# A change to a kernel

A Trainium2 kernel in Tile for eight cores. Each change is traced through the code before it is run; then its result is given, and at the end why.

## The inputs

From the reference program:

~~~python
kernel_name = 'mk_seq_preln_d1_jaxref_r4_5cbb7b'
_drawn_inputs = setup_float32
def setup_float32(seed: int=0):
    np.random.seed(seed)
    _w = jnp.asarray
    def _L0_attn_setup():
        import jax, jax.numpy as jnp
        import numpy as np
        B, S, E = (2, 1024, 256)
        H = 16
        W = 64
        def _chunk3(x):
            prev = jnp.pad(x[:, :-1], ((0, 0), (1, 0), (0, 0), (0, 0), (0, 0)))
            nxt = jnp.pad(x[:, 1:], ((0, 0), (0, 1), (0, 0), (0, 0), (0, 0)))
            return jnp.stack([prev, x, nxt], axis=-1)
        key = jax.random.key(0)
        ks = jax.random.split(key, 4)
        hs = jax.random.normal(ks[0], (B, S, E), jnp.float32)
        def lin(k):
            kw, kb = jax.random.split(k)
            return (jax.random.normal(kw, (E, E), jnp.float32) * 0.02, jax.random.normal(kb, (E,), jnp.float32) * 0.02)
        Wq, bq = lin(ks[1])
        Wk, bk = lin(ks[2])
        Wv, bv = lin(ks[3])
        return {'hidden_states': hs, 'Wq': Wq, 'bq': bq, 'Wk': Wk, 'bk': bk, 'Wv': Wv, 'bv': bv}
    _L0_attn_in = _L0_attn_setup()
    def _L0_ffn_setup():
        import jax, jax.numpy as jnp
        import numpy as np
        D = 256
        H = 1024
        E = 8
        TOPK = 2
        CAP_F = 1.25
        key = jax.random.key(0)
        ks = jax.random.split(key, 6)
        sc = 0.02
        return {'x': jax.random.normal(ks[0], (4, 512, D), jnp.float32), 'Wg': jax.random.normal(ks[1], (D, E), jnp.float32) * sc, 'bg': jnp.zeros((E,), jnp.float32), 'W1': jax.random.normal(ks[2], (E, D, H), jnp.float32) * sc, 'W2': jax.random.normal(ks[3], (E, D, H), jnp.float32) * sc, 'W3': jax.random.normal(ks[4], (E, H, D), jnp.float32) * sc}
    _L0_ffn_in = _L0_ffn_setup()
    _d = {'L0_attn_hidden_states': _L0_attn_in['hidden_states'], 'L0_attn_Wq': _L0_attn_in['Wq'], 'L0_attn_bq': _L0_attn_in['bq'], 'L0_attn_Wk': _L0_attn_in['Wk'], 'L0_attn_bk': _L0_attn_in['bk'], 'L0_attn_Wv': _L0_attn_in['Wv'], 'L0_attn_bv': _L0_attn_in['bv'], 'L0_ffn_Wg': _L0_ffn_in['Wg'], 'L0_ffn_bg': _L0_ffn_in['bg'], 'L0_ffn_W1': _L0_ffn_in['W1'], 'L0_ffn_W2': _L0_ffn_in['W2'], 'L0_ffn_W3': _L0_ffn_in['W3']}
    _x0 = _d['L0_attn_hidden_states']
    _d['L0_attn_hidden_states'] = jax.random.normal(jax.random.fold_in(jax.random.key(0), 1), (32, 512, 256), dtype=_x0.dtype)
    del _x0
    return _d
def setup_float32(seed=0):
    import zlib
    import numpy as np
    out = dict(_drawn_inputs(seed))
    spreads = {'L0_ffn_bg': (0.0, 0.749)}
    factors = {'L0_attn_Wq': 8.0,
     'L0_attn_bq': 8.0,
     'L0_attn_Wk': 8.0,
     'L0_attn_bk': 200.0,
     'L0_attn_bv': 2.787,
     'L0_ffn_Wg': 3.457,
     'L0_ffn_W1': 3.033,
     'L0_ffn_W2': 3.0,
     'L0_ffn_W3': 2.999}
    for name, (base, spread) in spreads.items():
        noise = np.random.default_rng([zlib.crc32(name.encode()), seed]).standard_normal(out[name].shape)
        drawn = base * np.exp(spread * noise) if base else spread * noise
        out[name] = jnp.asarray(drawn.astype(out[name].dtype))
    for name, factor in factors.items():
        out[name] = (out[name] * factor).astype(out[name].dtype)
    return out
def setup_inputs():
    return {k: jnp.asarray(v).astype(jnp.bfloat16) for k, v in setup_float32(0).items()}
~~~

## The kernel

This version passes the check below. Parts that the changes do not touch are left out, as marked.

~~~python
from contextlib import ExitStack
from itertools import chain
import concourse.bass as bass
import concourse.tile as tile
from concourse import mybir
from concourse.libnrt import PhysicalAddress, logical_to_physical_core_id
from concourse.masks import make_identity
from concourse.replica_groups import get_dma_mask_from_physical
from concourse.kernels.custom_comms.mesh import (
    tile_mesh_alltoall_device,
)
BF = mybir.dt.bfloat16
F16 = mybir.dt.float16
F32 = mybir.dt.float32
I32 = mybir.dt.int32
U32 = mybir.dt.uint32
ALU = mybir.AluOpType
ACTF = mybir.ActivationFunctionType
AX = mybir.AxisListType
NSTEP = 4
NE = 8
CAP = 2560
EPS = 1e-5
T1 = 2
PHASES = ((0, 1), (1, T1))
NPASS = -(-(18 - 1 - T1) // T1)
HALF = 1024
VS = 4096
RW = 304
BIG = 65536.0
DEN_LO = 1e-20
DEN_HI = 1e30
REDO = 32
GROUPS = [list(range(8))]
def input_shard_spec():
    return {}
def bc(ap, shape):
    return ap.to_broadcast(shape)
class K:
    def __init__(self, tc, ins, outs):
        self.tc = tc
        self.nc = tc.nc
        self.ins = ins
        self.out = outs[0]
    def consts(self, pool, psum):
        nc, ins = self.nc, self.ins
        self.ident = pool.tile([128, 128], F16, name="ident")
        make_identity(nc, self.ident[:])
        self.identb = identb = pool.tile([128, 128], BF, name="identb")
        make_identity(nc, identb[:])
        ones = pool.tile([128, 128], F16, name="ones")
        nc.vector.memset(ones[:], 1.0)
        self.ones = ones
        self.c128 = pool.tile([128, 128], F16, name="c128")
        nc.vector.memset(self.c128[:], 1.0 / 128)
        def mask(name, pattern, base, cm, op):
            m = pool.tile([128, 128], F16, name=name)
            nc.gpsimd.affine_select(m[:], ones[:], pattern, op, 0.0, base=base, channel_multiplier=cm)
            return m
        self.tri_incl = mask("tri_incl", [[1, 128]], 0, -1, ALU.is_ge)
        tri_strict = mask("tri_strict", [[1, 128]], 0, -1, ALU.is_gt)
        lt16 = mask("lt16", [[16, 8], [0, 16]], -1, -1, ALU.is_ge)
        le16b = pool.tile([128, 128], F16, name="le16b")
        nc.gpsimd.affine_select(
            le16b[:], ones[:], [[16, 8], [0, 16]], ALU.is_ge, 0.0, base=15, channel_multiplier=-1
        )
        self.m_lt = lt16
        self.m_le = le16b
        self.m_eq = pool.tile([128, 128], F16, name="m_eq")
        nc.vector.tensor_copy(self.m_eq[:], tri_strict[:])
        self.m_all0 = pool.tile([128, 128], F16, name="m_all0")
        p0 = pool.tile([128, 1], F32, name="p0")
        self.p0 = p0
        pi = pool.tile([128, 1], I32, name="pi")
        nc.gpsimd.iota(pi[:], [[0, 1]], base=0, channel_multiplier=1)
        pb = pool.tile([128, 1], I32, name="pb")
        nc.vector.tensor_single_scalar(pb[:], pi[:], 15, ALU.bitwise_and)
        nc.vector.tensor_single_scalar(p0[:], pb[:], 0.0, ALU.is_equal)
        nc.vector.tensor_scalar(self.m_all0[:], ones[:], p0[:], None, ALU.mult)
        self.m_pre = pool.tile([128, 128], F16, name="m_pre")
        nc.vector.tensor_scalar(self.m_pre[:], lt16[:], p0[:], None, ALU.mult)
        po = pool.tile([128, 1], I32, name="po")
        nc.vector.tensor_single_scalar(po[:], pi[:], 16, ALU.bitwise_and)
        modd = pool.tile([128, 1], F32, name="modd")
        nc.vector.tensor_single_scalar(modd[:], po[:], 0.0, ALU.not_equal)
        meven = pool.tile([128, 1], F32, name="meven")
        nc.vector.tensor_single_scalar(meven[:], po[:], 0.0, ALU.is_equal)
        self.modd, self.meven = modd, meven
        self.iota8 = pool.tile([128, 8], U32, name="iota8")
        nc.gpsimd.iota(self.iota8[:], [[1, 8]], base=0, channel_multiplier=0)
        nc.vector.tensor_single_scalar(self.base_loc[:], self.iota8[:], float(VS), ALU.mult)
        self.floor1 = pool.tile([128, 8], F32, name="floor1")
        nc.vector.tensor_single_scalar(self.floor1[:], self.base_loc[:], 128.0, ALU.add)
        i128 = pool.tile([128, 128], I32, name="i128")
        nc.gpsimd.iota(i128[:], [[1, 128]], base=0, channel_multiplier=0)
        self.iota128 = pool.tile([128, 128], F16, name="iota128")
        nc.vector.tensor_copy(self.iota128[:], i128[:])
        ih = pool.tile([128, 8, 3], I32, name="ih")
        nc.gpsimd.iota(ih[:], [[VS // 128, 8], [1, 3]], base=0, channel_multiplier=0)
        self.hlist = pool.tile([128, 24], F16, name="hlist")
        self.hlist0 = pool.tile([128, 24], F16, name="hlist0")
        nc.gpsimd.tensor_copy(self.hlist0[:], ih[:].rearrange("p a b -> p (a b)"))
        nc.gpsimd.tensor_copy(self.hlist[:], self.hlist0[:])
        ni = pool.tile([128, 16], I32, name="ni")
        nc.gpsimd.iota(ni[:], [[512, 4], [16, 4]], base=0, channel_multiplier=1)
        p48 = pool.tile([128, 1], I32, name="p48")
        nc.vector.tensor_single_scalar(p48[:], pi[:], 4, ALU.arith_shift_right)
        p48f = pool.tile([128, 1], F32, name="p48f")
        nc.vector.tensor_single_scalar(p48f[:], p48[:], 48.0, ALU.mult)
        self.nidx = pool.tile([128, 16], F32, name="nidx")
        nc.vector.tensor_scalar(self.nidx[:], ni[:], p48f[:], None, ALU.add)
        self.trash = [pool.tile([128, 1], F32, name=f"trash{ph}") for ph in range(2)]
        for ph in range(2):
            nc.vector.tensor_single_scalar(self.trash[ph][:], pi[:], float(HALF * (ph + 1)), ALU.add)
        self.mhalf = pool.tile([128, 4], F32, name="mhalf")
        nc.gpsimd.memset(self.mhalf[:], -0.5)
        cnt = pool.tile([128, 2], I32, name="cnt")
        nc.gpsimd.iota(cnt[:, 0:1], [[0, 1]], base=0, channel_multiplier=1)
        nc.gpsimd.iota(cnt[:, 1:2], [[0, 1]], base=127, channel_multiplier=-1)
        cf = pool.tile([128, 2], F32, name="cf")
        nc.vector.tensor_copy(cf[:], cnt[:])
        ge1 = pool.tile([128, 2], F32, name="ge1")
        nc.vector.tensor_single_scalar(ge1[:], cf[:], 63.5, ALU.is_lt)
        z1 = pool.tile([128, 2], F32, name="z1")
        nc.vector.tensor_single_scalar(z1[:], cf[:], 0.5, ALU.is_gt)
        nc.vector.tensor_mul(ge1[:], ge1[:], z1[:])
        nc.vector.tensor_mul(cf[:], cf[:], ge1[:])
# ... lines 128 to 130 left out
        for i, nm in enumerate(["Wq", "Wk", "Wv"]):
            w = pool.tile([128, 2, 256], BF, name="wld", bufs=2)
            nc.scalar.dma_start(w[:], ins["L0_attn_" + nm][:, :].rearrange("(t p) d -> p t d", p=128))
            ps = psum.tile([128, 2, 256], BF, name="tp", tag="tp")
            for t in range(2):
                for k in range(2):
                    nc.tensor.transpose(
                        ps[:, k, t * 128:(t + 1) * 128], w[:, t, k * 128:(k + 1) * 128], identb[:]
                    )
            o = pool.tile([128, 2, 256], BF, name="wT" + nm)
            if i == 0:
                nc.vector.tensor_single_scalar(o[:], ps[:], 0.25, ALU.mult)
            else:
                nc.vector.tensor_copy(o[:], ps[:])
            wT.append(o)
        self.WqT, self.WkT, self.WvT = wT
        bq16 = pool.tile([128, 2], BF, name="bq16")
# ... lines 148 to 150 left out
        self.bq = pool.tile([128, 2], F32, name="bq")
        nc.vector.tensor_single_scalar(self.bq[:], bq16[:], 0.25, ALU.mult)
        bk16 = pool.tile([128, 2], BF, name="bk16")
# ... lines 154 to 156 left out
        bk32 = pool.tile([128, 2], F32, name="bk32")
        nc.vector.tensor_single_scalar(bk32[:], bk16[:], -1.0, ALU.mult)
        hm = pool.tile([128, 8], F32, name="hm")
        nc.gpsimd.memset(hm[:], 1.0)
        hm2 = pool.tile([128, 8], F32, name="hm2")
        nc.gpsimd.affine_select(hm2[:], hm[:], [[-16, 8]], ALU.is_ge, 0.0, base=0, channel_multiplier=1)
        hm3 = pool.tile([128, 8], F32, name="hm3")
        nc.gpsimd.affine_select(hm3[:], hm2[:], [[16, 8]], ALU.is_ge, 0.0, base=15, channel_multiplier=-1)
        self.BKn = pool.tile([128, 2, 8], F16, name="BKn")
        for g in range(2):
            nc.vector.tensor_scalar(self.BKn[:, g, :], hm3[:], bk32[:, g:g + 1], None, ALU.mult)
        self.bv = pool.tile([128, 256], BF, name="bv")
        nc.scalar.dma_start(self.bv[:], ins["L0_attn_bv"][:].unsqueeze(0).to_broadcast([128, 256]))
        self.bg = pool.tile([128, 8], BF, name="bg")
        nc.scalar.dma_start(self.bg[:], ins["L0_ffn_bg"][:].unsqueeze(0).to_broadcast([128, 8]))
        self.Wg = pool.tile([128, 2, 8], BF, name="Wg")
        nc.scalar.dma_start(self.Wg[:], ins["L0_ffn_Wg"][:, :].rearrange("(k p) e -> p k e", p=128))
    def load_weights(self, pool, es):
        nc, ins = self.nc, self.ins
        for e in es:
            w1 = pool.tile([128, 2, 1024], BF, name=f"W1_{e}", bufs=1)
            nc.sync.dma_start(w1[:], ins["L0_ffn_W1"][e].rearrange("(k p) h -> p k h", p=128))
            w2 = pool.tile([128, 2, 1024], BF, name=f"W2_{e}", bufs=1)
            nc.sync.dma_start(w2[:], ins["L0_ffn_W2"][e].rearrange("(k p) h -> p k h", p=128))
            w3 = pool.tile([128, 8, 256], BF, name=f"W3_{e}", bufs=1)
            nc.sync.dma_start(w3[:], ins["L0_ffn_W3"][e].rearrange("(k p) d -> p k d", p=128))
            self.W1.append(w1)
            self.W2.append(w2)
            self.W3.append(w3)
    def rstd(self, pool, mv, tag):
        nc = self.nc
        ve = pool.tile([128, 4], F32, name="ve", tag=tag + "ve")
        nc.vector.tensor_single_scalar(ve[:], mv[:, :, 1], EPS, ALU.add)
        r = pool.tile([128, 4], F32, name="rs", tag=tag + "rs")
        nc.gpsimd.tensor_tensor(r[:], ve[:], self.mhalf[:], ALU.pow)
        nb = pool.tile([128, 4], F32, name="nb", tag=tag + "nb")
        nc.gpsimd.tensor_tensor(nb[:], mv[:, :, 0], r[:], ALU.mult)
        nc.gpsimd.tensor_scalar(nb[:], nb[:], -1.0, None, ALU.mult)
        return ve, r, nb
    def load_x(self, j):
        nc = self.nc
        x = self.ins["L0_attn_hidden_states"]
        xt = self.apool.tile([128, 4, 256], BF, name=f"xt{j}", bufs=1)
        nc.sync.dma_start(
            xt[:], x[bass.ds(self.pid + 8 * j, 1), :, :].rearrange("b (t p) d -> p (b t) d", p=128)
        )
        self.xt.append(xt)
    def norm1(self, j):
        nc, pool = self.nc, self.apool
        xt = self.xt[j]
        st = pool.tile([128, 4, 6], F32, name="st")
        mv = pool.tile([128, 4, 2], F32, name="mv")
# ... lines 209 to 217 left out
        xh = pool.tile([128, 4, 256], F16, name=f"xh{j % 3}", bufs=1)
        self.xh.append(xh)
        for t in range(4):
            nc.gpsimd.tensor_scalar(
                xh[:, t, :], xt[:, t, :], rs[:, t:t + 1], nb[:, t:t + 1], ALU.mult, ALU.add
            )
        yield
        yield
    def front(self, j, safe=False):
# ... lines 227 to 229 left out
        xT = pool.tile([128, 2, 576], F16, name="xT", bufs=1)
# ... lines 231 to 235 left out
        QT = pool.tile([128, 2, 512], F16, name="QT")
        Kb = pool.tile([128, 2, 8, 2, 64], F16, name="Kb")
# ... lines 238 to 240 left out
        for g in range(2):
            pss = []
            for W in (self.WqT, self.WkT):
                ps = self.pp.tile([128, 512], F32, name="pj", tag="pj")
                for k in range(2):
                    nc.tensor.matmul(
                        ps[:], W[:, k, g * 128:(g + 1) * 128], xT[:, k, 0:512], start=(k == 0), stop=(k == 1)
                    )
                pss.append(ps)
            yield
            Kr = pool.tile([128, 512], F16, name="Kr")
            nc.scalar.copy(Kr[:], pss[1][:])
            nc.vector.tensor_scalar(QT[:, g, :], pss[0][:], self.bq[:, g:g + 1], None, ALU.add)
            for par, m in ((0, self.meven), (1, self.modd)):
                nc.vector.tensor_scalar(
# ... lines 256 to 258 left out
        for w2 in range(2):
            pss = []
            for w in (2 * w2, 2 * w2 + 1):
                sh = w // 2
                ps = self.pp.tile([128, 2, 256], F32, name="pj", tag="pj")
                for ci in range(2):
                    c = 4 * (w % 2) + 2 * ci + sh
                    for k in range(2):
                        nc.tensor.matmul(
                            ps[:, ci, :], xT[:, k, c * 64:c * 64 + 128], self.WvT[:, k, :],
                            start=(k == 0), stop=False,
                        )
                    nc.tensor.matmul(ps[:, ci, :], self.c128[:], self.bv[:], start=False, stop=True)
                pss.append(ps)
            yield
            for w, ps in zip((2 * w2, 2 * w2 + 1), pss):
                sh = w // 2
                for par in range(2):
# ... lines 277 to 280 left out
                    if c < 6:
                        copy(Vb[lo:lo + 64, c:c + 3:2, :, par * 17:par * 17 + 16], src)
                    else:
                        for ci in range(2):
                            copy(Vb[lo:lo + 64, (c + 2 * ci) % 8, :, par * 17:par * 17 + 16], src[:, ci])
            yield
        ps = self.pp.tile([128, 2, 16], F32, name="pj", tag="pj")
        for mi, m in ((0, 0), (1, 3)):
            for g in range(2):
                nc.tensor.matmul(
                    ps[:, mi, g * 8:(g + 1) * 8], QT[:, g, m * 128:(m + 1) * 128], self.BKn[:, g, :],
                    start=True, stop=True,
                )
        yield
        if safe:
            nc.vector.tensor_copy(pad[:], ps[:])
        else:
            nc.scalar.activation(pad[:], ps[:], ACTF.Exp)
        yield
    def scores(self, j, g, k):
        nc = self.nc
        xt, QT, Kb, Vb, pad = self.fr[j]
        P = self.P[g]
        lo = 128 if k == 0 else 64
        hi = 384 if k == 3 else 448
        tiles = [self.psS.tile([128, 2, 512], F32, name=f"S{h}", tag=f"S{h}") for h in range(2)]
        for h in range(2):
            for ci in range(2):
                c = 2 * k + ci
                q0 = max(0, c - 1) * 64
                q1 = min(8, c + 2) * 64
                base = 64 if ci == 0 else 256
                if c == 0:
                    base = 128
                for r in (2 * h, 2 * h + 1):
                    nc.tensor.matmul(
                        tiles[h][:, r % 2, base:base + (q1 - q0)],
                        Kb[r * 32:(r + 1) * 32, g, c, :, :],
# ... lines 319 to 323 left out
    def pv(self, j, g, m):
        nc, pool = self.nc, self.apool
        xt, QT, Kb, Vb, pad = self.fr[j]
        P = self.P[g]
        if g == 0 and m == 0:
            self.at.append(pool.tile([128, 4, 256], F32, name="at"))
            self.dn.append(pool.tile([128, 64], F32, name="dn"))
        po = self.po.tile([128, 136], F32, name="po", tag="po")
        for r in range(4):
# ... lines 333 to 337 left out
            for i, (l, c) in enumerate(srcs):
                nc.tensor.matmul(
                    po[:, r * 34:(r + 1) * 34], l, Vb[:, c, g * 4 + r, :], start=(i == 0), stop=(i == len(srcs) - 1)
                )
        self.evac = (j, g, m, po)
    def finish_pv(self):
# ... lines 344 to 351 left out
        if m in (0, 3):
            den = pool.tile([128, 8], F32, name="den")
            nc.vector.scalar_tensor_tensor(
                den[:], pad[:, m // 3, g * 8:(g + 1) * 8], self.npad[:, m // 3:m // 3 + 1], pov[:, :, 16],
                ALU.mult, ALU.add,
            )
            nc.vector.reciprocal(rec, den[:])
        else:
            nc.vector.reciprocal(rec, pov[:, :, 16])
        nc.vector.tensor_tensor(
            at[:, m, g * 128:(g + 1) * 128].rearrange("p (h d) -> p h d", d=16),
            pov[:, :, 0:16],
            rec.unsqueeze(2).to_broadcast([128, 8, 16]),
            ALU.mult,
        )
# ... lines 367 to 382 left out
            def run(gens):
                return [p for p in gens if next(p, 0) is None]
# ... lines 385 to 413 left out
    def gather_ffn0(self):
        nc, pool = self.nc, self.apool
        self.xr0 = [
            pool.tile([128, 4, 256], F16, name=f"xr0{h}", tag=f"xh{1 + h}", bufs=1) for h in range(2)
        ]
        for e in range(NE - 1):
            nc.gpsimd.indirect_dma_start(
                self.xr0[e // 4][:, e % 4, :], None, self.xin[0][:, :],
                bass.IndirectOffsetOnAxis(ap=self.idx[0][0][:, e:e + 1], axis=0),
            )
            yield
    def ffn0(self):
# ... lines 426 to 428 left out
        y4 = pool.tile([128, 4, 256], BF, name="y4", tag="xT", bufs=1)
        def T(e):
            ps = self.pp.tile([128, 2, 128], F16, name="ftp0", tag="pj")
            for k in range(2):
                nc.tensor.transpose(ps[:, k, :], xr[e // 4][:, e % 4, k * 128:(k + 1) * 128], self.ident[:])
            yield
            XT[e] = pool.tile([128, 2, 128], F16, name="XT0", tag="Kr")
            nc.vector.tensor_copy(XT[e][:], ps[:])
        def A(e, u, h):
            ps = self.psS.tile([128, 2, 4, 128], F32, name=f"ab{u}", tag=f"S{u}")
            for i, W in enumerate((self.W1[e], self.W2[e])):
                for v in range(4):
                    hh = u * 4 + v
                    for k in range(2):
                        nc.tensor.matmul(
                            ps[:, i, v, :], W[:, k, hh * 128:(hh + 1) * 128], XT[e][:, k, :],
                            start=(k == 0), stop=(k == 1),
                        )
            sl = pool.tile([128, 4, 128], F32, name="sl0", tag="QT")
# ... lines 448 to 450 left out
        def W(e, h):
            py = self.pp.tile([128, 256], F32, name="py0", tag="pj")
            for hh in range(8):
                nc.tensor.matmul(py[:], h[:, hh, :], self.W3[e][:, hh, :], start=(hh == 0), stop=(hh == 7))
            yield
            nc.scalar.activation(y4[:, e % 4, :], py[:], ACTF.Copy, scale=inf[:, 1, e:e + 1])
            yield
            nc.gpsimd.indirect_dma_start(
                self.yy[0][:, :], bass.IndirectOffsetOnAxis(ap=didx[:, e:e + 1], axis=0),
                y4[:, e % 4, :], None, compute_op=ALU.add,
            )
        hs = [None] * NE
        def seq():
            yield [T(0)]
            for e in range(NE - 1):
                hs[e] = pool.tile([128, 8, 128], BF, name="h0", tag="Kb")
                yield [A(e, 0, hs[e])]
                if e + 1 < NE - 1:
                    yield [T(e + 1), A(e, 1, hs[e])]
                else:
                    yield [A(e, 1, hs[e])]
                if e:
                    yield [W(e - 1, hs[e - 1])]
            yield [W(NE - 2, hs[NE - 2])]
        live = []
        for new in seq():
            live = [g for g in live if next(g, 0) is None]
            for g in new:
# ... lines 479 to 485 left out
    def transposes(self, src, pool, tag):
        nc = self.nc
        ps = pool.tile([128, 2, 512], F16, name="tp", tag=tag)
        for t in range(4):
            for k in range(2):
                nc.tensor.transpose(
                    ps[:, k, t * 128:(t + 1) * 128], src[:, t, k * 128:(k + 1) * 128], self.ident[:]
                )
        return ps
    def post(self, j):
        nc, pool = self.nc, self.apool
        last = j == NSTEP - 1
        xt, x1, dn = self.xt[j], self.at[j], self.dn[j]
        st = pool.tile([128, 4, 6], F32, name="st2")
        mv = pool.tile([128, 4, 2], F32, name="mv2")
        lag = 1 if last else 2
        for t in range(4 + lag):
            if t >= lag:
# ... lines 504 to 506 left out
            if t < 4:
                (nc.vector if last else nc.gpsimd).tensor_tensor(x1[:, t, :], x1[:, t, :], xt[:, t, :], ALU.add)
            if t < 3 + lag:
                yield
        ve, rs, nb = self.rstd(pool, mv, "b")
        snd = pool.tile([128, 4, RW], F16, name="snd")
        for t in range(4):
            if last and t >= 2:
                nc.scalar.activation(
                    snd[:, t, 0:256], x1[:, t, :], ACTF.Identity, bias=nb[:, t:t + 1], scale=rs[:, t:t + 1]
                )
            else:
                (nc.vector if last else nc.gpsimd).tensor_scalar(
                    snd[:, t, 0:256], x1[:, t, :], rs[:, t:t + 1], nb[:, t:t + 1], ALU.mult, ALU.add
                )
        for _ in range((5, 3, 3, 1)[j]):
            yield
        xT = pool.tile([128, 2, 512], F16, name="x2T", bufs=1)
# ... lines 525 to 528 left out
        yield
        if last:
            nc.scalar.copy(xT[:, 0, :], tp[:, 0, :])
            nc.vector.tensor_copy(xT[:, 1, :], tp[:, 1, :])
        else:
            nc.vector.tensor_copy(xT[:], tp[:])
        gd = pool.tile([128, 2, 64], F32, name="gd")
        bad = pool.tile([128, 1], F32, name="bad")
        nc.vector.tensor_single_scalar(gd[:, 0, :], dn[:], 1.0 / DEN_HI, ALU.is_ge)
        nc.vector.scalar_tensor_tensor(gd[:, 1, :], dn[:], 1.0 / DEN_LO, gd[:, 0, :], ALU.is_le, ALU.mult)
        nc.vector.tensor_reduce(bad[:], gd[:, 1, :], AX.X, ALU.min)
        nc.vector.tensor_scalar(
            snd[:, :, 264:265], bad[:].unsqueeze(1).to_broadcast([128, 4, 1]), -1.0, 1.0, ALU.mult, ALU.add
        )
        yield
        pg = self.po.tile([128, 4, 8], F32, name="pg", tag="po")
        for t in range(4):
            for k in range(2):
                nc.tensor.matmul(
                    pg[:, t, :], xT[:, k, t * 128:(t + 1) * 128], self.Wg[:, k, :], start=(k == 0), stop=(k == 1)
                )
        yield
        lg = pool.tile([128, 4, 8], F32, name="lg")
        nc.vector.tensor_tensor(lg[:], pg[:], self.bg[:].unsqueeze(1).to_broadcast([128, 4, 8]), ALU.add)
        mx = pool.tile([128, 4, 8], F32, name="mx")
        mi = pool.tile([128, 4, 8], U32, name="mi")
        for t in range(4):
            nc.vector.max(mx[:, t, :], lg[:, t, :])
        for t in range(4):
            nc.vector.max_index(mi[:, t, :], mx[:, t, :], lg[:, t, :])
        dv = pool.tile([128, 4], F32, name="dv")
        nc.vector.tensor_sub(dv[:], mx[:, :, 1], mx[:, :, 0])
        o12 = snd[:, :, 265:281].rearrange("p t (c e) -> p t c e", c=2)
        nc.vector.tensor_tensor(
            o12, self.iota8[:].unsqueeze(1).unsqueeze(1).to_broadcast([128, 4, 2, 8]),
            mi[:, :, 0:2].unsqueeze(3).to_broadcast([128, 4, 2, 8]), ALU.is_equal,
        )
        nc.vector.tensor_add(snd[:, :, 256:264], snd[:, :, 265:273], snd[:, :, 273:281])
        yield
        th = pool.tile([128, 4], F32, name="th")
        nc.scalar.activation(th[:], dv[:], ACTF.Tanh, scale=0.5)
        for _ in range((2, 1, 1, 1)[j]):
            yield
        pc = self.po.tile([128, 5, 9], F32, name="pc", tag="po")
        for t in range(4):
            for u in range(t + 1):
                nc.tensor.matmul(
                    pc[:, t, 0:8],
                    (self.tri_incl if u == t else self.ones)[:],
                    snd[:, u, 256:264],
                    start=(u == 0),
                    stop=(u == t),
                )
        for u in range(4):
            nc.tensor.matmul(pc[:, 4, :], self.ones[:], snd[:, u, 256:265], start=(u == 0), stop=(u == 3))
        yield
        nc.vector.tensor_scalar(snd[:, :, 281], th[:], -0.5, 0.5, ALU.mult, ALU.add)
        nc.vector.tensor_scalar(snd[:, :, 282], th[:], 0.5, 0.5, ALU.mult, ALU.add)
        nc.vector.tensor_copy(snd[:, :, 283:291], pc[:, 0:4, 0:8])
        nc.vector.tensor_copy(snd[:, :, 291:300], pc[:, 4:5, :].to_broadcast([128, 4, 9]))
        yield
        rcv = self.apool.tile([128, 4, RW], F16, name="rcv")
        tile_mesh_alltoall_device(
            self.tc, rcv[:], snd[:], "R (S p) t f -> S (R p) t f", replica_groups=GROUPS
        )
        for ph in range(0 if j < 2 else 1, 2):
            for t in range(4):
                nc.sync.dma_start(self.nview(self.xin[ph], j, t), rcv[:, t, 0:256])
        for _ in range((4, 4, 4, 3)[j]):
            yield
        S = [128, 4, 8]
        pr = self.po.tile([128, 7, 9], F32, name="pr", tag="po")
        for t in range(4):
            for u in range(4):
                m = self.m_le if u < t else (self.m_eq if u == t else self.m_lt)
                nc.tensor.matmul(pr[:, t, 0:8], m[:], rcv[:, u, 256:264], start=(u == 0), stop=(u == 3))
        nc.tensor.matmul(pr[:, 5, :], self.m_pre[:], rcv[:, 0, 291:300], start=True, stop=True)
        for u in range(4):
            nc.tensor.matmul(pr[:, 4, 0:8], self.ones[:], rcv[:, u, 256:264], start=(u == 0), stop=(u == 3))
        nc.tensor.matmul(pr[:, 6, :], self.m_all0[:], rcv[:, 0, 291:300], start=True, stop=True)
        vals = self.vals[:, j]
        for a in range(2):
            eng = nc.vector if last else nc.gpsimd
            eng.tensor_copy(vals[:, a, :, 0], self.nidx[:, j * 4:(j + 1) * 4])
            eng.tensor_copy(vals[:, a, :, 1], rcv[:, :, 281 + a])
        yield
        slot = pool.tile(S, F32, name="slot")
        gp = pool.tile([128, 8], F32, name="gp")
        seq = pool.tile(S, F32, name="seq")
        nc.vector.tensor_tensor(gp[:], pr[:, 5, 0:8], self.base_glb[:, 0:8], ALU.add)
        nc.vector.tensor_tensor(
            slot[:], pr[:, 0:4, 0:8], self.base_loc[:].unsqueeze(1).to_broadcast(S), ALU.add
        )
        nc.vector.tensor_tensor(seq[:], rcv[:, :, 283:291], gp[:].unsqueeze(1).to_broadcast(S), ALU.add)
        nc.vector.tensor_scalar(seq[:], seq[:], CAP + 0.5, BIG, ALU.is_gt, ALU.mult)
        nc.vector.tensor_add(slot[:], slot[:], seq[:])
        prod = pool.tile([128, 2, 4, 8], F32, name="prod")
        nc.vector.tensor_tensor(
            prod[:], rcv[:, :, 265:281].rearrange("p t (c e) -> p c t e", c=2),
            slot[:].unsqueeze(1).to_broadcast([128, 2, 4, 8]), ALU.mult,
        )
        ia = pool.tile([128, 8], F32, name="ia")
        nc.vector.tensor_reduce(ia[:], prod[:].rearrange("p c t e -> p (c t) e"), AX.X, ALU.add)
        ii = pool.tile([128, 8], I32, name="ii")
        nc.vector.tensor_copy(ii[:], ia[:])
        hl = pool.tile([128, 2, 8], I32, name="hl")
        nc.vector.tensor_single_scalar(hl[:, 0], ii[:], 7, ALU.arith_shift_right)
        nc.vector.tensor_single_scalar(hl[:, 1], ii[:], 127, ALU.bitwise_and)
        hf = self.hf[:, j]
        nc.vector.tensor_copy(hf, hl[:])
        nc.vector.tensor_tensor(self.base_loc[:], pr[:, 4, 0:8], self.base_loc[:], ALU.add)
        nc.vector.tensor_tensor(self.base_glb[:], pr[:, 6, :], self.base_glb[:], ALU.add)
        if j == 1:
            nc.vector.tensor_tensor(self.base_loc[:], self.base_loc[:], self.floor1[:], ALU.max)
        yield
        if j == 0:
            yield
        parts = self.digits(pool, hf, vals, 8 if last else 4)
        yield
        if last:
            yield
        pi = self.po.tile([128, 2, 24], F32, name="pi", tag="po")
        self.invert(pi, parts)
        yield
        if j == 0:
            nc.vector.tensor_copy(self.info[:], pi[:])
        else:
            nc.vector.tensor_tensor(self.info[:], pi[:], self.info[:], ALU.add)
        if j == 1:
            self.finish_route(0)
            self.gathers = self.gather_ffn0()
            for _ in range(3):
                next(self.gathers)
        ms = pool.tile([128, 4, 2], F32, name="ms")
        nc.vector.tensor_add(ms[:], rcv[:, :, 300:302], rcv[:, :, 302:304])
        res = pool.tile([128, 4, 256], BF, name="res", bufs=1)
        for t in range(4):
            nc.gpsimd.tensor_scalar(
                res[:, t, :], rcv[:, t, 0:256], ms[:, t, 1:2], ms[:, t, 0:1], ALU.mult, ALU.add
            )
        for t in range(4):
            nc.sync.dma_start(self.nview(self.yy[j // 2], j, t), res[:, t, :])
    def digits(self, pool, hf, vals, nv):
        nc = self.nc
        eq = pool.tile([128, 8, 24], F16, name="eq")
        nc.vector.tensor_tensor(
            eq[:], self.hlist[:].unsqueeze(1).to_broadcast([128, 8, 24]),
            hf[:, 0].unsqueeze(2).to_broadcast([128, 8, 24]), ALU.is_equal,
        )
        oh = pool.tile([128, 8, 2, 24], F16, name="oh", bufs=1)
        nc.vector.tensor_tensor(
            oh[:], eq[:].unsqueeze(2).to_broadcast([128, 8, 2, 24]),
            vals.rearrange("p a t c -> p (a t) c").unsqueeze(3).to_broadcast([128, 8, 2, 24]), ALU.mult,
        )
        ols = []
        for i in range(8):
            ol = pool.tile([128, 128], F16, name="ol", bufs=8)
            (nc.vector if i < nv else nc.gpsimd).tensor_scalar(
                ol[:], self.iota128[:], hf[:, 1, i:i + 1], None, ALU.is_equal
            )
            ols.append(ol)
        return ols, oh
    def invert(self, pi, parts):
        ols, oh = parts
        for i in range(8):
            self.nc.tensor.matmul(pi[:], ols[i][:], oh[:, i], start=(i == 0), stop=(i == 7))
    def nview(self, d, j, t):
        return d[j * 512:(j + 1) * 512, :].rearrange("(r t p) f -> t r p f", r=8, t=4)[t]
    def finish_route(self, ph):
        nc = self.nc
        i0, nt = PHASES[ph]
        n = NE * nt
        src = self.info[:].rearrange("p a (e i) -> p a e i", e=NE)[:, :, :, i0:i0 + nt]
        f = self.cst.tile([128, 2, NE, nt], F32, name=f"inf{ph}")
        nc.vector.tensor_single_scalar(f[:], src, float(HALF * (ph + 1) - 1), ALU.min)
        f2 = f[:].rearrange("p a e i -> p a (e i)")
        gidx = self.cst.tile([128, n], I32, name=f"gidx{ph}")
        didx = self.cst.tile([128, n], I32, name=f"didx{ph}")
        d = self.cst.tile([128, n], F32, name=f"d{ph}")
        z = self.cst.tile([128, n], F32, name=f"z{ph}")
        nc.vector.tensor_copy(gidx[:], f2[:, 0])
        nc.vector.tensor_single_scalar(z[:], f2[:, 1], 0.0, ALU.is_equal)
        nc.vector.tensor_scalar(d[:], f2[:, 0], -1.0, self.trash[ph][:], ALU.mult, ALU.add)
        nc.vector.tensor_mul(d[:], d[:], z[:])
        nc.vector.tensor_add(didx[:], d[:], f2[:, 0])
        self.idx[ph] = (gidx, didx, f2)
    def ffn(self, ph, e):
        nc, pool = self.nc, self.fpool
        i0, nt = PHASES[ph]
        N = nt * 128
        gidx, didx, inf = self.idx[ph]
        xr = pool.tile([128, nt, 256], F16, name="xr", tag=f"xr{ph}", bufs=3)
# ... lines 721 to 727 left out
        ps = self.ptf.tile([128, 2, N], F16, name="ftp", tag="ftp")
        for i in range(nt):
            for k in range(2):
                nc.tensor.transpose(
                    ps[:, k, i * 128:(i + 1) * 128], xr[:, i, k * 128:(k + 1) * 128], self.ident[:]
                )
        XT = pool.tile([128, 2, N], F16, name="XT", tag=f"XT{ph}")
        nc.vector.tensor_copy(XT[:], ps[:])
        h = pool.tile([128, 8, N], BF, name="h", tag=f"h{ph}")
        U = 512 // N
        for u in range(8 // U):
            pa = self.pab.tile([128, U, N], F32, name="pa", tag="pa")
            pb = self.pab.tile([128, U, N], F32, name="pb", tag="pb")
            for p, W in ((pa, self.W1[e]), (pb, self.W2[e])):
                for v in range(U):
                    hh = u * U + v
                    for k in range(2):
                        nc.tensor.matmul(
                            p[:, v, :], W[:, k, hh * 128:(hh + 1) * 128], XT[:, k, :], start=(k == 0), stop=(k == 1)
                        )
            sl = pool.tile([128, U, N], F32, name="sl", tag="sl")
            nc.scalar.activation(sl[:], pa[:], ACTF.Silu)
            nc.vector.tensor_tensor(h[:, u * U:(u + 1) * U, :], sl[:], pb[:], ALU.mult)
        for i in range(nt):
            py = self.pyp.tile([128, 256], F32, name="py", tag="py")
            for hh in range(8):
                nc.tensor.matmul(
                    py[:], h[:, hh, i * 128:(i + 1) * 128], self.W3[e][:, hh, :], start=(hh == 0), stop=(hh == 7)
                )
            c = e * nt + i
            y = pool.tile([128, 256], BF, name="y", tag="y", bufs=4)
            nc.scalar.activation(y[:], py[:], ACTF.Copy, scale=inf[:, 1, c:c + 1])
            nc.gpsimd.indirect_dma_start(
# ... lines 761 to 763 left out
                None,
                compute_op=ALU.add,
            )
    def run(self):
        nc, tc = self.nc, self.tc
        self.pid = nc.sync.partition_id()
        with ExitStack() as outer:
            def sb(name, bufs=1, st=outer):
                return st.enter_context(tc.sbuf_pool(name=name, bufs=bufs))
            def pm(name, bufs=1, st=outer):
                return st.enter_context(tc.psum_pool(name=name, bufs=bufs))
            self.cst = cst = sb("cst")
            dram = outer.enter_context(tc.tile_pool(name="dram", bufs=1, space=bass.MemoryType.DRAM))
            self.xin = [dram.tile([HALF * (p + 1), 256], F16, name=f"xin{p}") for p in range(2)]
            self.yy = [dram.tile([HALF * (p + 1) + 128, 256], BF, name=f"yy{p}") for p in range(2)]
            self.hf = cst.tile([128, NSTEP, 2, 8], F32, name="hf")
            self.vals = cst.tile([128, NSTEP, 2, 4, 2], F16, name="vals")
            self.info = cst.tile([128, 2, 24], F32, name="info")
            self.idx = [None, None]
            self.base_loc = cst.tile([128, 8], F32, name="base_loc")
            self.base_glb = cst.tile([128, 9], F32, name="base_glb")
            nc.vector.memset(self.base_glb[:], 0.0)
            with tc.psum_pool(name="pt0", bufs=1) as pt0:
                self.consts(cst, pt0)
            self.zt = cst.tile([128, 256], BF, name="zt")
            nc.gpsimd.memset(self.zt[:], 0.0)
            with ExitStack() as mid:
# ... lines 791 to 794 left out
                with ExitStack() as inn:
                    ap1 = sb("att1", 1, inn)
                    self.psS, self.pp = pm("psS", 1, inn), pm("pp", 2, inn)
                    self.P = [ap1.tile([128, 4, 4, 512], BF, name=f"P{g}") for g in range(2)]
                    self.Vb = [ap1.tile([128, 8, 8, 34], F16, name=f"Vb{g}") for g in range(2)]
                    self.pad = [ap1.tile([128, 2, 16], F32, name=f"pad{g}") for g in range(2)]
# ... lines 801 to 831 left out
    def tail(self):
        nc, tc = self.nc, self.tc
        with tc.sbuf_pool(name="fin", bufs=1) as fp:
            fa = fp.tile([128, 8, 4096], BF, name="fa")
            NQ = 8
# ... lines 837 to 864 left out
    def ffn_pools(self, sb, pm, st):
        self.fpool = sb("ffn", 2, st)
        self.pab, self.ptf, self.pyp = pm("pab", 2, st), pm("ptf", 1, st), pm("pyp", 1, st)
        for w in (self.W1, self.W2, self.W3):
            del w[NE - 1:]
        self.load_weights(self.fpool, [NE - 1])
    def redo(self, sb, pm):
        nc, tc = self.nc, self.tc
        nc.vector.tensor_single_scalar(self.base_loc[:], self.iota8[:], float(VS), ALU.mult)
        nc.vector.memset(self.base_glb[:], 0.0)
        nc.vector.tensor_copy(self.hlist[:], self.hlist0[:])
        for i in range(8):
# ... lines 877 to 880 left out
        with ExitStack() as inn:
# ... lines 882 to 884 left out
            self.Vb = [ap1.tile([128, 8, 8, 34], F16, name=f"Vb{g}") for g in range(2)]
            self.pad = [ap1.tile([128, 2, 16], F32, name=f"pad{g}") for g in range(2)]
            self.Ps = [ap1.tile([128, 4, 128], BF, name=f"Ps{g}") for g in range(2)]
            self.nopad = ap1.tile([128, 2], F32, name="nopad")
            nc.vector.tensor_scalar(self.nopad[:], self.haspad[:], -1.0, 3e38, ALU.add, ALU.mult)
            for g in range(2):
                nc.gpsimd.memset(self.Ps[g][:, 0, 64:128], 0.0)
# ... lines 892 to 912 left out
    def extra(self, n, sb, pm):
        with ExitStack() as inn:
            self.ffn_pools(sb, pm, inn)
            with self.tc.For_i(0, n):
                self.extra_pass()
    def safe_attention(self, j):
        nc, pool = self.nc, self.spool
        xt, QT, Kb, Vb, pad = self.fr[j]
        mx = pool.tile([128, 4, 16], F32, name="smx")
        for m in range(4):
            c0, c1 = max(0, 2 * m - 1), min(8, 2 * m + 3)
            for g in range(2):
                for r in range(4):
                    rows, h = slice(r * 32, (r + 1) * 32), g * 8 + 2 * r
                    ps = self.psr.tile([128, c1 - c0, 2, 64], F32, name="sr", tag="sr")
                    nc.tensor.matmul(
                        ps[:].rearrange("p c q i -> p (c q i)"), QT[rows, g, m * 128:(m + 1) * 128],
                        Kb[rows, g, c0:c1, :, :].rearrange("p c q i -> p (c q i)"), start=True, stop=True,
                    )
                    for half in range(2):
# ... lines 933 to 935 left out
                        nc.vector.tensor_reduce(
                            mx[hs, m, h:h + 2], ps[hs, a0:a1].rearrange("p c q i -> p q c i"), AX.XY, ALU.max
                        )
        for i in range(2):
            pm = pool.tile([128, 16], F32, name="spm")
            nc.vector.tensor_scalar(pm[:], pad[:, i], self.nopad[:, i:i + 1], None, ALU.add)
            nc.vector.tensor_max(mx[:, 3 * i], mx[:, 3 * i], pm[:])
        nm = pool.tile([128, 2, 4, 16], BF, name="snm")
        nc.vector.tensor_single_scalar(nm[:, 0], mx[:], -1.0, ALU.mult)
        res = pool.tile([128, 4, 16], F32, name="sres")
# ... lines 946 to 952 left out
        self.at.append(self.apool.tile([128, 4, 256], F32, name="at"))
        self.dn.append(self.apool.tile([128, 64], F32, name="dn"))
        for m in range(4):
            for g in range(2):
                po = self.po.tile([128, 136], F32, name="po", tag="po")
                for r in range(4):
                    rows, h = slice(r * 32, (r + 1) * 32), g * 8 + 2 * r
                    L = pool.tile([128, 2, 2, 64], BF, name="sL")
                    nc.vector.tensor_copy(L[:], nm[:, :, m, h:h + 2].unsqueeze(3).to_broadcast([128, 2, 2, 64]))
                    P = self.Ps[r % 2]
                    ps = self.psr.tile([128, 4, 128], F32, name="sk", tag="sk")
                    cs = [(i, 2 * m - 1 + i) for i in range(4) if 0 <= 2 * m - 1 + i < 8]
                    for i, c in cs:
                        nc.tensor.matmul(
                            ps[:, i, :], Kb[rows, g, c, :, :], QT[rows, g, m * 128:(m + 1) * 128],
                            start=True, stop=False,
                        )
                        for a in range(2):
                            nc.tensor.matmul(
                                ps[:, i, :], L[:, a].rearrange("p q i -> p (q i)"), self.identb[:],
                                start=False, stop=(a == 1),
                            )
                    for i, c in cs:
                        lo, hi = (0, 64, 128)[i == 3:][0], 64 if i == 0 else 128
                        nc.scalar.activation(P[:, i, lo:hi], ps[:, i, lo:hi], ACTF.Exp)
                    for i, c in cs:
                        nc.tensor.matmul(
                            po[:, r * 34:(r + 1) * 34], P[:, i, :], Vb[:, c, g * 4 + r, :],
                            start=(i == cs[0][0]), stop=(i == cs[-1][0]),
# ... lines 982 to 984 left out
    def overflow(self):
        nc, pool = self.nc, self.fpool
        ti = pool.tile([128, 3, NSTEP, 8], I32, name="ti", bufs=1)
        nc.vector.tensor_copy(ti[:, 0], self.hf[:, :, 0, :])
        nc.vector.tensor_single_scalar(ti[:, 1], ti[:, 0], 31, ALU.bitwise_and)
        tf = pool.tile([128, 2, NSTEP * 8], F32, name="tf", bufs=1)
# ... lines 991 to 995 left out
        hit = pool.tile([128, NPASS], F16, name="hit", bufs=1)
        junk = pool.tile([128, NSTEP * 8], F32, name="junk", bufs=1)
        for p in range(NPASS):
            nc.vector.tensor_single_scalar(junk[:], tf[:, 0], 1 + T1 + T1 * p - 0.5, ALU.is_ge)
            with nc.allow_low_precision("counts up to 32"):
                nc.vector.tensor_reduce(hit[:, p:p + 1], junk[:], AX.X, ALU.max)
        ps = self.pyp.tile([128, NPASS], F32, name="po_hit", tag="py")
        nc.tensor.matmul(ps[:], self.ones[:], hit[:], start=True, stop=True)
        need = pool.tile([128, NPASS + 1], F32, name="need", bufs=1)
        nc.vector.tensor_single_scalar(need[:, 0:NPASS], ps[:], 0.5, ALU.is_ge)
        nc.vector.tensor_reduce(need[:, NPASS:], need[:, 0:NPASS], AX.X, ALU.add)
        bad = pool.tile([128, 1], F32, name="badg", bufs=1)
        nc.vector.tensor_scalar(bad[:], self.base_glb[:, 8:9], 0.5, float(REDO), ALU.is_ge, ALU.mult)
        over = self.cst.tile([128, 1], I32, name="over")
        nc.vector.tensor_add(over[:], need[:, NPASS:], bad[:])
        return over
    def extra_pass(self):
        nc, pool = self.nc, self.fpool
        nc.vector.tensor_single_scalar(self.hlist[:], self.hlist[:], float(T1), ALU.add)
        pi = self.pyp.tile([128, 2, 24], F32, name="pi2", tag="py")
        for j in range(NSTEP):
            self.invert(pi, self.digits(pool, self.hf[:, j], self.vals[:, j], 4))
            if j == 0:
                nc.vector.tensor_copy(self.info[:], pi[:])
            else:
                nc.vector.tensor_tensor(self.info[:], pi[:], self.info[:], ALU.add)
        self.finish_route(1)
        for e in range(NE):
            self.ffn(1, e)
def kernel(tc, ins, outs):
    K(tc, ins, outs).run()
~~~

## The check

Each version is built for the chip and then run in the instruction-level simulator with its race detector on. The run must end, and the outputs must be finite and agree with the reference within bounds. A version can fail by a data race, a semaphore race, a deadlock, NaN or inf, wrong values, a read of memory that it has not written, or a refusal by the build. The simulator fills memory that was never written with NaN and refuses most reads of bytes that still belong to an earlier tile. Tile gives a tile its slot at its first write; tiles of one tag take their slots in the order in which the code first writes them, while other ready work may be reordered; a deadlock over slots is found when the kernel is built.

## Change 1, to the kernel above

~~~diff
--- before.py
+++ after.py
@@ -612,32 +612,44 @@
             eng.tensor_copy(vals[:, a, :, 0], self.nidx[:, j * 4:(j + 1) * 4])
             eng.tensor_copy(vals[:, a, :, 1], rcv[:, :, 281 + a])
         yield
+        eng = nc.vector if last else nc.gpsimd
+        if not last:
+            prs = pool.tile([128, 7, 9], F32, name="prs")
+            nc.vector.tensor_copy(prs[:], pr[:])
+            pr = prs
         slot = pool.tile(S, F32, name="slot")
         gp = pool.tile([128, 8], F32, name="gp")
         seq = pool.tile(S, F32, name="seq")
-        nc.vector.tensor_tensor(gp[:], pr[:, 5, 0:8], self.base_glb[:, 0:8], ALU.add)
-        nc.vector.tensor_tensor(
+        eng.tensor_tensor(gp[:], pr[:, 5, 0:8], self.base_glb[:, 0:8], ALU.add)
+        eng.tensor_tensor(
             slot[:], pr[:, 0:4, 0:8], self.base_loc[:].unsqueeze(1).to_broadcast(S), ALU.add
         )
-        nc.vector.tensor_tensor(seq[:], rcv[:, :, 283:291], gp[:].unsqueeze(1).to_broadcast(S), ALU.add)
-        nc.vector.tensor_scalar(seq[:], seq[:], CAP + 0.5, BIG, ALU.is_gt, ALU.mult)
-        nc.vector.tensor_add(slot[:], slot[:], seq[:])
+        eng.tensor_tensor(seq[:], rcv[:, :, 283:291], gp[:].unsqueeze(1).to_broadcast(S), ALU.add)
+        eng.tensor_scalar(seq[:], seq[:], CAP + 0.5, BIG, ALU.is_gt, ALU.mult)
+        eng.tensor_add(slot[:], slot[:], seq[:])
         prod = pool.tile([128, 2, 4, 8], F32, name="prod")
-        nc.vector.tensor_tensor(
+        eng.tensor_tensor(
             prod[:], rcv[:, :, 265:281].rearrange("p t (c e) -> p c t e", c=2),
             slot[:].unsqueeze(1).to_broadcast([128, 2, 4, 8]), ALU.mult,
         )
         ia = pool.tile([128, 8], F32, name="ia")
-        nc.vector.tensor_reduce(ia[:], prod[:].rearrange("p c t e -> p (c t) e"), AX.X, ALU.add)
+        if last:
+            nc.vector.tensor_reduce(ia[:], prod[:].rearrange("p c t e -> p (c t) e"), AX.X, ALU.add)
+        else:
+            for w in (4, 2):
+                eng.tensor_tensor(prod[:, :, :, 0:w], prod[:, :, :, 0:w], prod[:, :, :, w:2 * w], ALU.add)
+            eng.tensor_tensor(
+                ia[:].rearrange("p (c t) -> p c t", c=2), prod[:, :, :, 0], prod[:, :, :, 1], ALU.add
+            )
         ii = pool.tile([128, 8], I32, name="ii")
-        nc.vector.tensor_copy(ii[:], ia[:])
+        eng.tensor_copy(ii[:], ia[:])
         hl = pool.tile([128, 2, 8], I32, name="hl")
         nc.vector.tensor_single_scalar(hl[:, 0], ii[:], 7, ALU.arith_shift_right)
         nc.vector.tensor_single_scalar(hl[:, 1], ii[:], 127, ALU.bitwise_and)
         hf = self.hf[:, j]
         nc.vector.tensor_copy(hf, hl[:])
-        nc.vector.tensor_tensor(self.base_loc[:], pr[:, 4, 0:8], self.base_loc[:], ALU.add)
-        nc.vector.tensor_tensor(self.base_glb[:], pr[:, 6, :], self.base_glb[:], ALU.add)
+        eng.tensor_tensor(self.base_loc[:], pr[:, 4, 0:8], self.base_loc[:], ALU.add)
+        eng.tensor_tensor(self.base_glb[:], pr[:, 6, :], self.base_glb[:], ALU.add)
         if j == 1:
             nc.vector.tensor_tensor(self.base_loc[:], self.base_loc[:], self.floor1[:], ALU.max)
         yield
~~~

### Trace

1. The diff in order.
 - New `eng`: VectorE for j = 3, GpSimd for j = 0..2. It repeats the name bound inside the `for a` loop.
 - New `prs` [128,7,9] F32 in `self.apool` for j < 3, filled by a VectorE copy of all of `pr`. The name `pr` is then rebound to it.
 - `gp`, `slot`, `seq` (three ops) and `prod` move to `eng`.
 - `ia`: `tensor_reduce` stays for j = 3. For j < 3 it becomes a tree over the last dim: 8 to 4 to 2 to 1.
 - `ii` conversion moves to `eng`; `hl` and `hf` stay on VectorE.
 - The `base_loc` and `base_glb` updates move to `eng`; the `floor1` max stays on VectorE.

2. GpSimd operands and memory. The Trainium skill's PSUM page says GpSimd cannot touch PSUM. For j = 0, 1, 2, does any `eng` op still name PSUM? The uses are `pr[:, 5, 0:8]`, `pr[:, 0:4, 0:8]`, `pr[:, 4, 0:8]` and `pr[:, 6, :]`. All follow `pr = prs`, so they name SBUF. For j = 3 the branch is skipped, `pr` stays in PSUM and `eng` is `nc.vector`; each op then has one PSUM input beside an SBUF one (`base_glb`, `base_loc`). No operand reaches GpSimd from PSUM.

3. The tree. `prod` is [128,2,4,8]. With w = 4, columns 0..3 gain columns 4..7; with w = 2, columns 0..1 gain 2..3; the last op adds column 0 and column 1 into `ia` viewed as [128,2,4]. The in-place output has the same access pattern as in0, and in1 is disjoint from it. Index order c*4+t equals the `(c t)` order of the reduce. The one-hot factor from `snd[:, :, 265:281]` leaves one nonzero term out of eight, so the sum is the same in any order. Values reach 7*4096 plus local counts, plus BIG = 65536 when the position exceeds the cap, all below 2^24 and exact in F32. Consecutive ops are per partition, with 16 partitions per core unchanged, and Tile places semaphores for the read-after-write on `prod`. The arithmetic holds.

4. Conversion `ii`. An integral F32 goes to I32 on GpSimd; no fraction is present, so the rounding mode is irrelevant. The `arith_shift_right` and `bitwise_and` remain on VectorE and read `ii` after Tile's cross-engine wait.

5. State carried across steps. `base_loc` for j = 0 is written by VectorE in `consts` (`nc.vector.tensor_single_scalar(self.base_loc[:], ...)`), then read by GpSimd for `slot` and updated by GpSimd; at j = 1 the `floor1` max on VectorE follows that update; at j = 2 GpSimd reads the result; at j = 3 VectorE reads it. `base_glb` follows a similar chain from its memset. Every link is a tile access, which Tile orders. No race arises from the moves.

6. Who writes the bytes that the new copy reads? The copy is `nc.vector.tensor_copy(prs[:], pr[:])`, covering rows 0..6 and columns 0..8, 63 F32 per partition. The writers of `pr` are:
 - `pr[:, t, 0:8]` for t = 0..3: rows 0..3, columns 0..7, offsets 0..7, 9..16, 18..25, 27..34.
 - `pr[:, 4, 0:8]`: offsets 36..43.
 - `pr[:, 5, :]`: offsets 45..53.
 - `pr[:, 6, :]`: offsets 54..62.
 That is 32 + 8 + 9 + 9 = 58 words. The copy reads 63. The five left over are column 8 of rows 0..4: offsets 8, 17, 26, 35 and 44.

7. Is any of these five filled by another line? Could the matmul with `start=True` fill them? The Trainium skill's PSUM page says that such a matmul clears the written-bits over the bank and leaves the unaddressed bytes with their old data, so it does not write zeros. No memset of `pr` stands between its first matmul and the copy; the printed run from `pr = self.po.tile(...)` to the copy is complete. The five words therefore have no writer under the name `pr`.

8. What do those bytes hold? `pr` is `self.po.tile([128, 7, 9], F32, name="pr", tag="po")`. The tag "po" is shared with the attention output `po` [128,136], with `pg` [128,4,8], `pc` [128,5,9] and `pi`. For j = 0, attention `po` tiles come earlier in code order: `pv` writes `po[:, r * 34:(r + 1) * 34]` for r = 0..3, words 0..135. The number of slots of `self.po` is in a left-out line, so the immediate predecessor is not known. It does not matter: in a reused slot the words hold another tile's data, and in a fresh one they hold the NaN fill. Either way the copy reads five words on each of 128 partitions that this tile never wrote.

9. Did the earlier version do the same read? It read `pr[:, 5, 0:8]`, `pr[:, 0:4, 0:8]`, `pr[:, 4, 0:8]` and `pr[:, 6, :]`, all subsets of the 58 words. The sibling `pc` is likewise read as `pc[:, 0:4, 0:8]` and `pc[:, 4:5, :]`, exactly its written parts. So the whole-tile read is new to this diff.

10. Would the gap stay harmless because nobody uses `prs[:, 0:5, 8]`? The later uses stop at column 7 for rows 0..5 and take column 8 only in row 6, so no output value would be wrong. But the check is on the read itself: the simulator refuses most reads of bytes that still belong to an earlier tile. The copy names those bytes directly, so lack of later use does not close it.

11. Remaining places. `prs` adds 252 bytes per partition per buffer, small growth; the pool's total cannot be formed since its allocation is left out. A slot deadlock over `prs` would need a holder that waits on a later one; its last readers are the base updates in the same `post`, none of which depends on a later `post`. The PSUM side gains one VectorE reader and loses the later ones, so the "po" slot is freed earlier. The copy follows the seven matmul groups through Tile's dependency on `pr`, so no bank conflict is left unordered.

12. Forecast. The moved arithmetic is exact, legal and ordered. One fault is left, certain on every schedule: at j = 0, the first `post` to reach it, the full copy of `pr` reads five words per partition that no matmul of this tile wrote. It is expected to stop the run there as a read of unwritten or stale memory, before any output could show NaN.

Verdict before the run: it reads memory that it has not written, or goes out of bounds (chance of passing: 5 in 100).

### Result

The version read memory that it had not written, or went out of bounds.

~~~text
concourse.bass_interp.WorkerFailure: Worker process crashed during simulation: 1 (exit code 1), 2 (exit code 1), 3 (exit code 1), 4 (exit code 1), 5 (exit code 1), 6 (exit code 1), 7 (exit code 1), 8 (exit code 1)
Worker 1 raised RuntimeError: Attempt to read data for psum tensor pr_1495 (id: 111) accessed memory that's potentially conflicting with
- po_1399 (line 331, id: 103)
(The other workers' errors are in this exception's `raised`, and on stderr.)
~~~

## Trying a fix

Steps 6 and 8 found it: `pr_1495` is the `pr` read whole into `prs`, and `po_1399`, line 331, is the attention `po` whose bytes remain. The copy must name only the 58 written words; narrowing it leaves the matmuls alone.

~~~diff
--- before.py
+++ after.py
@@ -616,5 +616,6 @@
         if not last:
             prs = pool.tile([128, 7, 9], F32, name="prs")
-            nc.vector.tensor_copy(prs[:], pr[:])
+            nc.vector.tensor_copy(prs[:, 0:5, 0:8], pr[:, 0:5, 0:8])
+            nc.vector.tensor_copy(prs[:, 5:7, :], pr[:, 5:7, :])
             pr = prs
         slot = pool.tile(S, F32, name="slot")
~~~

The two copies read 40 and 18 words, all written by this tile's matmuls, and cover every later read of `prs`. Space is unchanged and one VectorE instruction is added. The remaining risk is a fault that the early stop hid in the GpSimd operations, such as an unsupported operand form or the conversion to I32; their values are integral and small, so a pass is likely. Chance of passing: 88 in 100.

The patched version passed the check.

The run confirms that reading only written words of `pr` ends the refusal, and that the GpSimd moves agree with the reference. It says nothing of a chip, where the patched version was not run. The patch cures the fault: no unwritten word is named any more. The two new copies were tested only together. It gives up nothing of the change beyond the single whole-tile copy, and the printed lines show no other place to mend.

## Why change 1 failed

The rule comes from the check: most reads, such as this copy, may name only bytes that their own tile has written, and there bytes that still belong to an earlier tile are refused whether or not their values are used. Before the change, reads such as `pr[:, 0:4, 0:8]` stayed inside the written words.

On a chip (not run) only the checker objects: the Trainium skill's PSUM page says unwritten bytes keep old readable data, and the printed code never uses `prs[:, 0:5, 8]`.

The trace in hindsight. The forecast was right, and step 6 decided it with its count. Step 8 left open whether the slot was reused or fresh, since the slot count of `self.po` is in a left-out line; the message settles it as reused for the `pr` it names. It does not say which `j` that was, so the part of step 12 that places the stop at j = 0 is not confirmed. Step 10's point that an unused value does not excuse the read is borne out. The pool total in step 11 could not be formed from the printed lines, but the failing version was built and reached the simulator, and the patched version, which also keeps `prs`, passed the check. That pass also bears out steps 2 to 5 on the moved operations.

To carry over. When several sliced reads of a tile are replaced by one whole-tile copy, count the words that the tile's writers fill against the words the copy reads. A gap is an unwritten read even if its values are never used later, and the simulator refuses it where the bytes still belong to an earlier tile.
